# A change to a kernel

A Trainium2 kernel in Tile. Each change is traced through the code before it is run; then its result is given, and at the end why.

## The inputs

From the reference program:

~~~python
kernel_name = 'mk_conv_seq_d2_conv_nchw256_46142e'
def setup_inputs(seed: int = 0):
    np.random.seed(seed)
    _w = jnp.asarray
    def _rec_inputs():
        import jax
        import jax.numpy as jnp
        _gk = jax.random.key(seed)
        x = 7.22e-05 + 1 * jax.random.normal(jax.random.fold_in(_gk, 1), (8, 256, 64, 64), jnp.float32)
        return x
    x = _rec_inputs()
    def _L0_conv_setup():
        import jax, jax.numpy as jnp
        import numpy as np
        B, C, H, W = (8, 256, 64, 64)
        HEADS = 8
        R = 4
        EPS = 1e-06
        key = jax.random.key(seed)
        ks = jax.random.split(key, 6)
        s = lambda k, shape: jax.random.normal(k, shape, jnp.float32) * 0.02
        return {'x': jax.random.normal(ks[0], (B, C, H, W), jnp.float32), 'w_q': s(ks[1], (C, C)), 'w_kv': s(ks[2], (2 * C, C)), 'w_sr': s(ks[3], (C, C, R, R)), 'norm_g': jnp.ones((C,), jnp.float32), 'norm_b': jnp.zeros((C,), jnp.float32), 'w_out': s(ks[4], (C, C)), 'gamma_s': jnp.ones((1,), jnp.float32)}
    _L0_conv_all = _L0_conv_setup()
    _L0_conv_in = {k: v for k, v in _L0_conv_all.items() if k in ('w_q', 'w_kv', 'w_sr', 'norm_g', 'norm_b', 'w_out', 'gamma_s', )}
    del _L0_conv_all
    def _L1_conv_setup():
        import jax, jax.numpy as jnp
        import numpy as np
        DIM = 8
        ATT_EPS = 1e-15
        BN_EPS = 1e-06
        def _relu_linear_att(ms, H, W):
            B = ms.shape[0]
            d = DIM
            qkv = ms.reshape(B, -1, 3 * d, H * W).transpose(0, 1, 3, 2)
            q = jax.nn.relu(qkv[..., :d])
            k = jax.nn.relu(qkv[..., d:2 * d])
            v = qkv[..., 2 * d:]
            v = jnp.pad(v, ((0, 0), (0, 0), (0, 0), (0, 1)), constant_values=1.0)
            kv = jnp.einsum('bhnd,bhne->bhde', k, v)
            out = jnp.einsum('bhnd,bhde->bhne', q, kv)
            out = out[..., :-1] / (out[..., -1:] + ATT_EPS)
            return out.transpose(0, 1, 3, 2).reshape(B, -1, H, W)
        key = jax.random.key(seed)
        ks = jax.random.split(key, 6)
        B, C, H, W = (8, 256, 64, 64)
        td = 256
        return {'x': jax.random.normal(ks[0], (B, C, H, W), jnp.float32), 'w_qkv': jax.random.normal(ks[1], (3 * td, C), jnp.float32) * 0.05, 'w_dw': jax.random.normal(ks[2], (3 * td, 1, 5, 5), jnp.float32) * 0.05, 'w_pw': jax.random.normal(ks[3], (96, 8, 8), jnp.float32) * 0.05, 'w_proj': jax.random.normal(ks[4], (C, 2 * td), jnp.float32) * 0.05, 'bn_gamma': jnp.ones((C,), jnp.float32), 'bn_beta': jnp.zeros((C,), jnp.float32), 'bn_mean': jnp.zeros((C,), jnp.float32), 'bn_var': jnp.ones((C,), jnp.float32)}
    _L1_conv_all = _L1_conv_setup()
    _L1_conv_in = {k: v for k, v in _L1_conv_all.items() if k in ('w_qkv', 'w_dw', 'w_pw', 'w_proj', 'bn_gamma', 'bn_beta', 'bn_mean', 'bn_var', )}
    del _L1_conv_all
    return {
        "x": x,
        "L0_conv_w_q": _L0_conv_in["w_q"],
        "L0_conv_w_kv": _L0_conv_in["w_kv"],
        "L0_conv_w_sr": _L0_conv_in["w_sr"],
        "L0_conv_norm_g": _L0_conv_in["norm_g"],
        "L0_conv_norm_b": _L0_conv_in["norm_b"],
        "L0_conv_w_out": _L0_conv_in["w_out"],
        "L0_conv_gamma_s": _L0_conv_in["gamma_s"],
        "L1_conv_w_qkv": _L1_conv_in["w_qkv"],
        "L1_conv_w_dw": _L1_conv_in["w_dw"],
        "L1_conv_w_pw": _L1_conv_in["w_pw"],
        "L1_conv_w_proj": _L1_conv_in["w_proj"],
        "L1_conv_bn_gamma": _L1_conv_in["bn_gamma"],
        "L1_conv_bn_beta": _L1_conv_in["bn_beta"],
        "L1_conv_bn_mean": _L1_conv_in["bn_mean"],
        "L1_conv_bn_var": _L1_conv_in["bn_var"],
    }
~~~

## The kernel

This version passes the check below. Parts that the changes do not touch are left out, as marked.

~~~python
from contextlib import ExitStack
from types import SimpleNamespace
import concourse.bass as bass
import concourse.tile as tile
from concourse import mybir
from concourse._compat import with_exitstack
from concourse.masks import make_identity
F32 = mybir.dt.float32
AF = mybir.ActivationFunctionType
ALU = mybir.AluOpType
AX = mybir.AxisListType
P = 128
C = 256
HH = WW = 64
HW = HH * WW
R = 4
NB = HH // R
NK = NB * NB
HEADS = 8
D0 = C // HEADS
D1 = 8
NH = P // D1
KS = 5
QB = 512
NG = HW // QB
LN_EPS = 1e-6
BN_EPS = 1e-6
ATT_EPS = 1e-15
E_BUFS = 12
SUM_MAX = 1e17
INVERSE_MAX = 1e25
PW = WW + KS - 1
RS = 16
NS = HH // RS
BR = QB // WW
PE_TAPS = 6
@with_exitstack
def general(
    ctx: ExitStack,
    tc: tile.TileContext,
    x: bass.AP,
    w_sr: bass.AP,
# ... lines 43 to 53 left out
):
    nc = tc.nc
    B = x.shape[0]
    const = ctx.enter_context(tc.tile_pool(name="g_const", bufs=1))
    xpool = ctx.enter_context(tc.tile_pool(name="g_xpool", bufs=2))
    one = ctx.enter_context(tc.tile_pool(name="g_one", bufs=1))
    two = ctx.enter_context(tc.tile_pool(name="g_two", bufs=2))
    psum = ctx.enter_context(tc.tile_pool(name="g_psum", bufs=1, space=bass.MemoryType.PSUM))
    def bank(name):
        return psum.tile([P, 512], F32, tag="mm", name=name, bufs=4)
    def load_x(b):
        xt = xpool.tile([P, 2, HW], F32, tag="x", name=f"x_g")
        src = x[b].rearrange("(c p) n -> p c n", p=P)
        for i in range(4):
            n = HW // 4
            nc.sync.dma_start(xt[:, :, i * n : (i + 1) * n], src[:, :, i * n : (i + 1) * n])
        return xt
    def load(src, name):
        t = const.tile(list(src.shape), F32, tag=name, name=name)
        nc.sync.dma_start(t, src)
        return t
    wsr = const.tile([P, 2, R * R, C], F32, tag="wsr", name="wsr")
# ... lines 76 to 87 left out
    ident = const.tile([P, P], F32, tag="ident", name="ident")
    make_identity(nc, ident)
    mean_w = const.tile([P, P], F32, tag="mean_w", name="mean_w")
    nc.vector.memset(mean_w, 1.0 / C)
    mhalf = const.tile([P, 2], F32, tag="mhalf", name="mhalf")
    nc.vector.memset(mhalf, -0.5)
    wbd = const.tile([P, 6, P], F32, tag="wbd", name="wbd")
# ... lines 95 to 101 left out
    taps = list(range(KS * KS))
    dve_taps, pe_taps = taps[: len(taps) - PE_TAPS], taps[len(taps) - PE_TAPS :]
    wtap = const.tile([P, 2, PE_TAPS, P], F32, tag="wtap", name="wtap")
    for t in range(2):
        for i, tap in enumerate(pe_taps):
            nc.vector.tensor_scalar_mul(wtap[:, t, i], wbd[:, t], wdw[:, t, tap : tap + 1])
    bn = const.tile([P, 3, 2], F32, tag="bn", name="bn")
# ... lines 109 to 113 left out
    nc.vector.tensor_sub(shift, vec[:, 3], shift)
    def steps(todo):
        for _ in todo:
            pass
    def keys_values(b, xt, kk, vv):
        taps_x = xt.rearrange("p c (i r j s) -> p c i r j s", r=R, s=R, j=WW // R)
        xr = two.tile([P, 2, NK], F32, tag="e", name=f"xr_g", bufs=4)
        for oc in range(2):
            ps = bank(f"sr_g_{oc}")[:, :NK]
            n = 0
            for ci in range(2):
                for tap in range(R * R):
# ... lines 126 to 133 left out
                    if n % 8 == 0:
                        yield
            nc.scalar.copy(xr[:, oc], ps)
        mean = bank(f"mean_g")[:, :NK]
        for ci in range(2):
# ... lines 139 to 142 left out
        sq = two.tile([P, 2, NK], F32, tag="e", name=f"sq_g", bufs=4)
# ... lines 144 to 156 left out
        rstd = two.tile([P, 2, 2], F32, tag="rstd", name=f"rstd_g")
        nc.vector.tensor_scalar_add(rstd[:, 0], var[:, 0:2], LN_EPS)
        nc.gpsimd.tensor_tensor(rstd[:, 1], rstd[:, 0], mhalf, ALU.pow)
        wide = two.tile([P, 2, P], F32, tag="e", name=f"wide_g", bufs=4)
        nc.scalar.copy(wide, rstd[:, 1].unsqueeze(2).to_broadcast([P, 2, P]))
        yield
        rs = bank(f"rs_g")[:, :NK]
        for kc in range(2):
            nc.tensor.matmul(rs[:, kc * P : (kc + 1) * P], wide[:, kc], ident, start=True, stop=True)
        yield
        for ci in range(2):
# ... lines 168 to 172 left out
        for oc in range(2):
            ps = bank(f"k_g_{oc}")[:, :NK]
            for ci in range(2):
                nc.tensor.matmul(
                    ps, wkv[:, ci, oc * P : (oc + 1) * P], xr[:, ci], start=(ci == 0), stop=(ci == 1)
                )
            nc.scalar.copy(kk[:, oc], ps)
        yield
        for kc in range(2):
            ps = bank(f"v_g_{kc}")[:, :C]
            for ci in range(2):
                nc.tensor.matmul(
                    ps, xr[:, ci, kc * P : (kc + 1) * P], wkv[:, ci, C:], start=(ci == 0), stop=(ci == 1)
                )
            nc.scalar.copy(vv[:, kc], ps)
        yield
    def layer0(b, xt):
        kk = one.tile([P, 2, NK], F32, tag="kk", name=f"kk_g")
        vv = one.tile([P, 2, C], F32, tag="vv", name=f"vv_g")
        yield from keys_values(b, xt, kk, vv)
        def queries(g, c):
            ps = bank(f"q_g_{g}_{c}")
            for ci in range(2):
                nc.tensor.matmul(
                    ps,
                    wq[:, ci, c * P : (c + 1) * P],
                    xt[:, ci, g * QB : (g + 1) * QB],
                    start=(ci == 0),
                    stop=(ci == 1),
                )
            qs = two.tile([P, QB], F32, tag="q", name=f"q_g_{g}_{c}")
            nc.scalar.mul(qs, ps, D0**-0.5)
            return qs
        def scores(w):
            g, c, h, bp = w["at"]
            rows = slice(h * D0, (h + 1) * D0)
            u = f"g_{g}_{c}_{h}_{bp}"
            sc = psum.tile([P, 2, NK], F32, tag="sc", name=f"sc_{u}", bufs=2)
            for j in range(2):
                blk = 2 * bp + j
                nc.tensor.matmul(
                    sc[:, j], w["q"][rows, blk * P : (blk + 1) * P], kk[rows, c], start=True, stop=True
                )
            nmax = two.tile([P, 2], F32, tag="nmax", name=f"nmax_{u}")
            nc.vector.tensor_reduce(nmax, sc, AX.X, ALU.max, negate=True)
            w["e"] = two.tile([P, 2, NK], F32, tag="e", name=f"e_{u}", bufs=4)
            for j in range(2):
                nc.scalar.activation(
# ... lines 221 to 223 left out
                    bias=nmax[:, j : j + 1],
                    accum_out=w["sums"][:, 2 * bp + j, h : h + 1],
                )
        def turned(w):
            u = "_".join(map(str, w["at"]))
            pt = bank(f"et_g_{u}").rearrange("p (k j n) -> p k j n", k=2, j=2)
            for kc in range(2):
                for j in range(2):
                    nc.tensor.transpose(pt[:, kc, j], w["e"][:, j, kc * P : (kc + 1) * P], ident)
            w["et"] = two.tile([P, 2, 2, P], F32, tag="et", name=f"et_g_{u}", bufs=3)
            nc.scalar.copy(w["et"], pt)
        def valued(w):
            g, c, h, bp = w["at"]
            if h == bp == 0:
                w["group"]["av"] = psum.tile([P, 4, 4, D0], F32, tag="av", name=f"av_g_{g}_{c}")
# ... lines 239 to 248 left out
        def normed(w):
            u = f"g_{w['at'][0]}_{w['at'][1]}"
            rsum = two.tile([P, 4, 4], F32, tag="rsum", name=f"rsum_{u}")
            nc.vector.reciprocal(rsum, w["sums"])
            tok = two.tile([P, 4, 4, D0], F32, tag="tok", name=f"tok_{u}", bufs=3)
            nc.vector.tensor_tensor(
                tok, w["group"]["av"], rsum.unsqueeze(3).to_broadcast([P, 4, 4, D0]), ALU.mult
            )
            return tok
        def rows_again(g, c, tok):
            pt = bank(f"a_g_{g}_{c}")
            for blk in range(4):
                nc.tensor.transpose(
                    pt[:, blk * P : (blk + 1) * P], tok[:, blk].rearrange("p h d -> p (h d)"), ident
                )
            a = two.tile([P, QB], F32, tag="att", name=f"att_g_{g}_{c}")
            nc.scalar.copy(a, pt)
            return a
        def added(g, att):
            cols = slice(g * QB, (g + 1) * QB)
            for oc in range(2):
                ps = bank(f"o_g_{g}_{oc}")
                for c in range(2):
                    nc.tensor.matmul(
                        ps, wout[:, c, oc * P : (oc + 1) * P], att[c], start=(c == 0), stop=(c == 1)
                    )
                nc.vector.scalar_tensor_tensor(
                    xt[:, oc, cols], ps, gam[:, 0:1], xt[:, oc, cols], ALU.mult, ALU.add
                )
        order = [(g, c, h, bp) for g in range(HW // QB) for c in range(2) for h in range(4) for bp in range(2)]
        per = 8
        work, q, att, toks = {}, {0: queries(0, 0)}, {}, {}
        for n in range(len(order) + 6):
            if n < len(order):
                g, c, h, bp = order[n]
                if n % per == 0:
                    u = f"g_{g}_{c}"
                    sums = two.tile([P, 4, 4], F32, tag="sums", name=f"sums_{u}")
# ... lines 287 to 305 left out
    def qkv_strip(b, xt, chunk, s, made):
        u = f"g_{chunk}_{s}"
        st = two.tile([P, RS + 4, PW], F32, tag="strip", name=f"strip_{u}", bufs=4)
# ... lines 309 to 315 left out
        lo, hi = max(s * RS - 2, 0), min((s + 1) * RS + 2, HH)
        n_pieces = -(-(hi - lo) // BR)
        cuts = [lo + (hi - lo) * i // n_pieces for i in range(n_pieces + 1)]
        for r0, r1 in zip(cuts, cuts[1:]):
# ... lines 320 to 332 left out
            yield
    def tap_view(st, tap, row, rows):
        dy, dx = tap // KS, tap % KS
        return st[:, row + dy : row + dy + rows, dx : dx + WW]
    def depthwise(st, dw, chunk, which):
        for i, tap in enumerate(which):
            src, w = tap_view(st, tap, 0, RS), wdw[:, chunk, tap : tap + 1]
            if i == 0:
                nc.vector.tensor_scalar_mul(dw, src, w)
            else:
                nc.vector.scalar_tensor_tensor(dw, src, w, dw, ALU.mult, ALU.add)
            yield
    def inside(name, st, func):
        flat = two.tile([P, RS * WW], F32, tag="flat", name=name)
        nc.scalar.activation(
            flat.rearrange("p (r w) -> p r w", w=WW), st[:, 2 : RS + 2, 2 : PW - 2], func
        )
        return flat
    def kv_sums(b, t, s, strips, dws, sums, kvm):
        if s == 0:
            sums[t] = psum.tile([P, 2, C], F32, tag="kv", name=f"kv_g_{t}")
        kv = sums[t]
# ... lines 355 to 357 left out
        for i in range(n_tiles):
# ... lines 359 to 369 left out
            kt = two.tile([P, 2, P], F32, tag="kt", name=f"kt_{u}")
            nc.scalar.activation(kt, pt[:, :, 0], AF.Relu)
            vt = two.tile([P, 2, P + 1], F32, tag="vt", name=f"vt_{u}")
# ... lines 373 to 384 left out
        if s == NS - 1:
            for src in range(2):
                m = one.tile([P, P + NH], F32, tag=f"kvm{t}{src}", name=f"kvm_g_{t}_{src}")
# ... lines 388 to 391 left out
    def apply(b, s, xt, strips, dws, kvm):
# ... lines 393 to 410 left out
        for k in range(RS // BR):
            u = f"g_{s}_{k}"
            att = one.tile([P, 4, QB], F32, tag="att1", name=f"att1_{u}")
            tok = None
            for i in range(QB // P + 1):
                last, tok = tok, None
                if i < QB // P:
                    tok = two.tile([P, 2, 2, P], F32, tag="tok", name=f"tok1_{u}_{i}", bufs=3)
                    den = two.tile([P, 2, 2, 2, NH], F32, tag="den", name=f"den_{u}_{i}")
# ... lines 420 to 445 left out
            for oc in range(2):
# ... lines 447 to 451 left out
                y = two.tile([P, QB], F32, tag="y", name=f"y_{u}_{oc}")
# ... lines 453 to 458 left out
    def layer1(b, xt):
        jobs = [(2 * part + t, s, taps) for t in range(2) for s in range(NS) for part in (1, 2)]
        jobs += [(t, s, dve_taps) for s in range(NS) for t in range(2)]
        sums, kvm = {}, {}
        use, pace, ready, pair = iter(()), 1.0, [], []
        steps(qkv_strip(b, xt, *jobs[0][:2], ready))
        for n, (chunk, s, which) in enumerate(jobs):
            st = ready.pop()
            dw = two.tile([P, RS, WW], F32, tag="dw", name=f"dw_g_{chunk}_{s}", bufs=4)
# ... lines 468 to 489 left out
        for _ in use:
# ... lines 491 to 496 left out
def phase(dy, dx):
    return dy // 2 * 8 + dx // 2 * 4 + dy % 2 * 2 + dx % 2
@with_exitstack
def first_pass(ctx: ExitStack, tc: tile.TileContext, a, fine, planes, x2d, kvd, wtd):
    nc = tc.nc
    B = a.x.shape[0]
    const = ctx.enter_context(tc.tile_pool(name="const", bufs=1))
    xpool = ctx.enter_context(tc.tile_pool(name="xpool", bufs=2))
    two = ctx.enter_context(tc.tile_pool(name="two", bufs=2))
    psum = ctx.enter_context(tc.tile_pool(name="psum", bufs=1, space=bass.MemoryType.PSUM))
    def bank(name):
        return psum.tile([P, 512], F32, tag="mm", name=name, bufs=5)
    def load(src, name):
        t = const.tile(list(src.shape), F32, tag=name, name=name)
        nc.sync.dma_start(t, src)
        return t
    x_tiles = {}
    def load_x(b):
        x_tiles[b] = xpool.tile([P, 2, HW], F32, tag="x", name=f"x_{b}")
        src = a.xp[b].rearrange("(c p) n -> p c n", p=P)
        for s in range(NG):
            cols = slice(s * QB, (s + 1) * QB)
            nc.sync.dma_start(x_tiles[b][:, :, cols], src[:, :, cols])
# ... lines 520 to 528 left out
    ident = const.tile([P, P], F32, tag="ident", name="ident")
    make_identity(nc, ident)
    mean_w = const.tile([P, P], F32, tag="mean_w", name="mean_w")
    nc.vector.memset(mean_w, 1.0 / C)
    ones_w = const.tile([P, D0], F32, tag="ones_w", name="ones_w")
    nc.vector.memset(ones_w, 1.0)
    mhalf = const.tile([P, 2], F32, tag="mhalf", name="mhalf")
    nc.vector.memset(mhalf, -0.5)
    seen = const.tile([P, 4 * B * NG], F32, tag="seen", name="seen")
    vt = const.tile([P, 4, 2, 4, D0 + 1], F32, tag="vt", name="vt")
    nc.gpsimd.memset(vt[:, :, :, :, D0:], 1.0)
    kva = const.tile([P, 2, D0 + 1], F32, tag="kva", name="kva")
    def conv_weights():
        for j in (2, 4, 3, 5, 0, 1):
            n = 6 if j >= 2 else 4
            wd = two.tile([P, 16, 6, 16], F32, tag="wd", name=f"wd_{j}", bufs=1)
# ... lines 545 to 547 left out
            for i in range(8):
                w = two.tile([P, 2, 6 * 16, D1], F32, tag="wb", name=f"wb_{j}_{i}", bufs=1)
# ... lines 550 to 559 left out
    def keys_values(b):
        xt = x_tiles[b]
        ln = lambda name: two.tile([P, 2, NK], F32, tag="ln", name=f"{name}_{b}", bufs=3)
        xr = ln("xr")
        ps = psum.tile([P, QB], F32, tag="sr", name=f"sr_{b}").rearrange("p (o k) -> p o k", o=2)
        taps = sorted((phase(dy, dx), dy * R + dx) for dy in range(R) for dx in range(R))
        for f, tap in taps:
            w = two.tile([P, 2, C], F32, tag="wsr", name=f"wsr_{b}_{f}", bufs=4)
# ... lines 568 to 599 left out
        rstd = two.tile([P, 2, 2], F32, tag="rstd", name=f"rstd_{b}")
# ... lines 601 to 614 left out
        kk = two.tile([P, 2, NK], F32, tag="kk", name=f"kk_{b}")
        vv = two.tile([P, 2, C], F32, tag="vv", name=f"vv_{b}")
        kks[b], vvs[b] = kk, vv
        for oc in range(2):
            ps = bank(f"k_{b}_{oc}")[:, :NK]
            for ci in range(2):
                nc.tensor.matmul(
                    ps, wkv[:, ci, oc * P : (oc + 1) * P], xr[:, ci], start=(ci == 0), stop=(ci == 1)
                )
            nc.scalar.copy(kk[:, oc], ps)
        yield
        for kc in range(2):
            ps = bank(f"v_{b}_{kc}")[:, :C]
            for ci in range(2):
                nc.tensor.matmul(
                    ps, xr[:, ci, kc * P : (kc + 1) * P], wkv[:, ci, C:], start=(ci == 0), stop=(ci == 1)
                )
            nc.scalar.copy(vv[:, kc], ps)
        yield
    def queries(b, s, c):
        ps = bank(f"q_{b}_{s}_{c}")
        for ci in range(2):
            nc.tensor.matmul(
                ps,
                wq[:, ci, c * P : (c + 1) * P],
                x_tiles[b][:, ci, s * QB : (s + 1) * QB],
                start=(ci == 0),
                stop=(ci == 1),
            )
        qs = two.tile([P, QB], F32, tag="q", name=f"q_{b}_{s}_{c}")
        nc.scalar.copy(qs, ps)
        return qs
    def scores(b, s, c, kc, qs):
        scs = [bank(f"sc_{b}_{s}_{c}_{kc}_{h}") for h in range(4)]
        for h in range(4):
            rows = slice(h * D0, (h + 1) * D0)
            nc.tensor.matmul(
                scs[h], kks[b][rows, c, kc * P : (kc + 1) * P], qs[rows], start=True, stop=True
            )
        es = []
        for h in range(4):
            e = two.tile([P, QB], F32, tag="e", name=f"e_{b}_{s}_{c}_{kc}_{h}", bufs=E_BUFS)
            nc.scalar.activation(e, scs[h], AF.Exp, scale=D0**-0.5)
            es.append(e)
        return es
    sums, flats, stages = {}, {}, {}
    def valued(b, s, c, kc, es):
        if kc == 0:
            sums["av"] = psum.tile([P, QB], F32, tag="av", name=f"av_{b}_{s}_{c}")
        for h in range(4):
            cols = slice(h * D0, (h + 1) * D0)
            nc.tensor.matmul(
                sums["av"][cols],
                vvs[b][:, kc, c * P + h * D0 : c * P + (h + 1) * D0],
                es[h],
                start=(kc == 0),
                stop=(kc == 1),
            )
    def joined(es0, es1):
        for h in range(4):
            nc.gpsimd.tensor_tensor(es0[h], es0[h], es1[h], ALU.add)
    def counted(b, s, c, es):
        sums["den"] = psum.tile([P, QB], F32, tag="den", name=f"den_{b}_{s}_{c}")
        for h in range(4):
            nc.tensor.matmul(sums["den"][h * D0 : (h + 1) * D0], ones_w, es[h], start=True, stop=True)
    def normed(b, s, c):
        av, den = sums["av"], sums["den"]
        i = 2 * ((b * NG + s) * 2 + c)
        att = two.tile([P, QB], F32, tag="att", name=f"att_{b}_{s}_{c}", bufs=4)
        r = two.tile([P, QB], F32, tag="rden", name=f"rden_{b}_{s}_{c}")
        nc.scalar.copy(att, av)
        nc.vector.reciprocal(r, den)
        nc.vector.tensor_mul(att, att, r)
        nc.scalar.activation(den, den, AF.Copy, accum_out=seen[:, i : i + 1])
        nc.scalar.activation(den, r, AF.Copy, accum_out=seen[:, i + 1 : i + 2])
        return att
    def added(b, s, att, oc):
        xt, cols = x_tiles[b], slice(s * QB, (s + 1) * QB)
        ps = bank(f"o_{b}_{s}_{oc}")
        for c in range(2):
            nc.tensor.matmul(ps, wout[:, c, oc * P : (oc + 1) * P], att[c], start=(c == 0), stop=(c == 1))
        nc.vector.scalar_tensor_tensor(
            xt[:, oc, cols], ps, gam[:, 0:1], xt[:, oc, cols], ALU.mult, ALU.add
        )
        nc.sync.dma_start(x2d[b][oc * P : (oc + 1) * P, cols], xt[:, oc, cols])
    def new_stage(b, s):
        st = two.tile([P, 6, 2, NB + 1, NB + 1], F32, tag="stage", name=f"stage_{b}_{s}")
        row, col = (0 if s // 4 else NB), (0 if s // 2 % 2 else NB)
        v = st.rearrange("p j f y x -> p (j f) y x")
        nc.gpsimd.memset(v[:, :, row], 0.0)
        nc.gpsimd.memset(v[:, :, :, col], 0.0)
        return st
    def interior(st, s):
        y, x = s // 4, s // 2 % 2
        return st[:, :, :, y : y + NB, x : x + NB]
    def qkv(b, s, st, j):
        ps = bank(f"qkv_{b}_{s}_{j}")
        for ci in range(2):
            nc.tensor.matmul(
                ps,
                wqkv[:, ci, j * P : (j + 1) * P],
                x_tiles[b][:, ci, s * QB : (s + 1) * QB],
                start=(ci == 0),
                stop=(ci == 1),
            )
        dst, src = interior(st, s)[:, j], ps.rearrange("p (f y x) -> p f y x", f=2, y=NB)
        if j < 2:
            nc.scalar.copy(dst, src)
        else:
            if j == 2:
                flats[b, s] = two.tile([P, 4, QB], F32, tag="flat", name=f"flat_{b}_{s}", bufs=1)
            flat = flats[b, s][:, j - 2]
            if j % 2:
                nc.vector.tensor_copy(flat, ps)
            else:
                nc.scalar.copy(flat, ps)
            nc.vector.tensor_copy(dst, flat.rearrange("p (f y x) -> p f y x", f=2, y=NB))
        cls, al = s // 2, s % 2
        nc.sync.dma_start(
# ... lines 734 to 737 left out
    def turned(b, s, i):
        pt = bank(f"kvt_{b}_{s}_{i}").rearrange("p (j d) -> p j d", j=4)
        for j in range(4):
            nc.tensor.transpose(pt[:, j], flats[b, s][:, j, i * P : (i + 1) * P], ident)
        if i == 0:
            kts[b, s] = two.tile([P, 4, 2, P], F32, tag="kt", name=f"kt_{b}_{s}", bufs=1)
        nc.scalar.activation(kts[b, s][:, i], pt[:, 0:2], AF.Relu)
        nc.vector.tensor_copy(vt[:, i, :, :, :D0], pt[:, 2:4].rearrange("p t (j d) -> p t j d", j=4))
    def summed(b, s):
        kt = kts.pop((b, s))
        kv = bank(f"kv_{b}_{s}")[:, : 2 * (D0 + 1)].rearrange("p (t e) -> p t e", t=2)
        for i in range(4):
            for t in range(2):
                for j in range(4):
                    cols = slice(j * D0, (j + 1) * D0)
                    nc.tensor.matmul(
                        kv[cols, t],
                        kt[:, i, t, cols],
                        vt[:, i, t, j],
                        start=(i == t == 0),
                        stop=(i == 3),
                        skip_group_check=True,
                    )
        if s == 0:
            nc.vector.tensor_copy(kva, kv)
        else:
            nc.vector.tensor_add(kva, kva, kv)
        if s == NG - 1:
            m = two.tile([P, 2, P + NH], F32, tag="kvm", name=f"kvm_{b}", bufs=1)
            spread_sums(nc, m, msk, kva)
            nc.sync.dma_start(kvd[b], m)
    weights = conv_weights()
    for _ in keys_values(0):
        pass
    load_x(1)
    order = [(b, s, c, kc) for b in range(B) for s in range(NG) for c in range(2) for kc in range(2)]
    q, es, att, fill = {0: queries(0, 0, 0)}, {}, {}, []
    ahead = iter(())
    def after(b, s):
        def make_out(oc):
            return lambda: added(b, s, [att[b, s, 0], att[b, s, 1]], oc)
        def make_qkv(j):
            def go():
                if j == 2:
                    stages[b, s] = new_stage(b, s)
                qkv(b, s, stages[b, s], j)
            return go
        def make_turned(i):
            return lambda: turned(b, s, i)
# ... lines 787 to 792 left out
        ]
    n_all = len(order)
    for n in range(n_all + 7):
        m = n - 1
# ... lines 797 to 799 left out
        if 0 <= m < n_all:
            valued(*order[m], es[m])
            if order[m][3] == 1:
                counted(*order[m][:3], es.pop(m - 1))
                es.pop(m)
                att[order[m][:3]] = normed(*order[m][:3])
        if n < n_all and kc == 1:
            joined(es[n - 1], es[n])
        if n >= 10 and (n - 10) % 4 == 0:
            summed((n - 10) // 4 // NG, (n - 10) // 4 % NG)
        if n < n_all and kc == 0 and n + 2 < n_all:
            q.pop(n // 2 - 1, None)
            q[n // 2 + 1] = queries(*order[n + 2][:3])
        if n >= 6 and (n - 6) % 4 == 0 and (n - 6) // 4 < B * NG:
            fill += after((n - 6) // 4 // NG, (n - 6) // 4 % NG)
        next(weights, None)
        if n < n_all:
            b, at = n // 32, n % 32
            if b + 1 < B:
                if at == 10 and b > 0:
                    load_x(b + 1)
                if at == 12:
                    ahead = keys_values(b + 1)
                if 12 <= at < 20:
                    next(ahead)
                    next(ahead)
                elif at >= 20:
                    next(ahead, None)
        if fill:
            for f in fill.pop(0):
                f()
    for _ in weights:
        pass
    both = const.tile([P, 2], F32, tag="both", name="both")
    nc.vector.tensor_reduce(both, seen.rearrange("p (n k) -> p k n", k=2), AX.X, ALU.add)
    total = bank("total")[:, :2]
    nc.tensor.matmul(total, mean_w, both, start=True, stop=True)
    fits = const.tile([P, 4], F32, tag="fits", name="fits")
    nc.vector.tensor_scalar(fits[:, 0:1], total[:, 0:1], SUM_MAX / C, None, ALU.is_le)
# ... lines 839 to 841 left out
def spread_sums(nc, m, msk, kva):
    for t in range(m.shape[1]):
        nc.vector.tensor_tensor(
            m[:, t, :P].rearrange("p (j e) -> p j e", e=D0),
            msk.rearrange("p (j e) -> p j e", e=D0),
            kva[:, t : t + 1, :D0].to_broadcast([P, 4, D0]),
            ALU.mult,
        )
        nc.vector.tensor_scalar_mul(m[:, t, P:], msk[:, ::D1], kva[:, t, D0:])
@with_exitstack
def second_pass(ctx: ExitStack, tc: tile.TileContext, a, planes, wtd, repd):
    nc = tc.nc
    B = a.x.shape[0]
    const = ctx.enter_context(tc.tile_pool(name="const2", bufs=1))
    two = ctx.enter_context(tc.tile_pool(name="two2", bufs=2))
    psum = ctx.enter_context(tc.tile_pool(name="psum2", bufs=1, space=bass.MemoryType.PSUM))
    def bank(name):
        return psum.tile([P, 512], F32, tag="mm", name=name, bufs=7)
    units = [(t, k, b) for t in range(2) for k in range(4) for b in range(B)]
    wt, data, cells = {}, {}, {}
    def load_weights(u, src):
        t, k, b = units[u]
        w = two.tile([P, 4, 6 * P], F32, tag="w", name=f"w_{t}_{k}_{src}", bufs=4)
        nc.sync.dma_start(w, wtd[2 + 2 * src + t][:, 4 * k : 4 * k + 4])
        wt[t, k, src] = w
    def load_data(u, src):
        t, k, b = units[u]
        d = two.tile([P, 4, (NB + 1) ** 2], F32, tag="d", name=f"d_{u}_{src}", bufs=6)
        nc.sync.dma_start(d, planes[b, 2 + 2 * src + t][4 * k : 4 * k + 4].rearrange("g p e -> p g e"))
        data[u, src] = d.rearrange("p g (y x) -> p g y x", x=NB + 1)
    def paired(u, src):
        d = data.pop((u, src))
        c = two.tile([P, 3, 4, (NB + 1) * NB // 2], F32, tag="c", name=f"c_{u}_{src}", bufs=3)
        v = c.rearrange("p n g (y x) -> p n g y x", x=NB // 2)
        d0, d1, d2 = (d[:, :, :, i : i + NB - 1 : 2] for i in range(3))
        nc.vector.tensor_sub(v[:, 0], d0, d1)
        nc.vector.tensor_sub(v[:, 1], d2, d1)
        nc.gpsimd.tensor_copy(v[:, 2], d1)
        cells[u, src] = c
    for src in range(2):
        load_weights(0, src)
        load_data(0, src)
    msk = const.tile([P, D0], F32, tag="msk", name="msk")
    nc.sync.dma_start(msk, a.mask4)
    rep_w = const.tile([P, P], F32, tag="rep_w", name="rep_w")
    nc.sync.dma_start(rep_w, a.replicate)
    vts = []
    for i in range(2):
        vts.append(const.tile([P, 2, 16, D0 + 1], F32, tag=f"vt{i}", name=f"vt{i}"))
        nc.gpsimd.memset(vts[i][:, :, :, D0:], 1.0)
    load_data(1, 0)
    load_data(1, 1)
    made, state = {}, {}
    def convolve(u, src):
        t, k, b = units[u]
        c, w = cells.pop((u, src)), wt[t, k, src]
        ps = [bank(f"cv_{u}_{src}_{i}") for i in range(3)]
        for g in range(4):
            for i in range(3):
                for da in range(2):
                    n = 2 * da + i if i < 2 else 4 + da
                    nc.tensor.matmul(
                        ps[i][:, g * P : (g + 1) * P],
                        c[:, i, g, da * (NB // 2) : da * (NB // 2) + P],
                        w[:, g, n * P : (n + 1) * P],
                        start=(da == 0),
                        stop=(da == 1),
                    )
        both = two.tile([P, QB], F32, tag="both", name=f"both_{u}_{src}")
        nc.scalar.copy(both, ps[2])
        if src == 0:
            made[u] = (two.tile([P, 2, 16, D0], F32, tag="kt", name=f"kt_{u}"), vts[u % 2])
        split = lambda ap: ap.rearrange("p (g f o) -> p g f o", g=4, f=16)
        for i in range(2):
            dst = made[u][src][:, i, :, :D0].rearrange("p f (g o) -> p g f o", g=4)
            if src == 0:
                s = two.tile([P, QB], F32, tag="s", name=f"s_{u}_{i}", bufs=3)
                nc.vector.tensor_add(s, ps[i], both)
                nc.scalar.activation(dst, split(s), AF.Relu)
            else:
                nc.vector.tensor_add(dst, split(ps[i]), split(both))
    def summed(u):
        kt, vt = made.pop(u)
        kv = psum.tile([P, QB], F32, tag="kv", name=f"kv_{u}")[:, : D0 + 1]
        for i in range(32):
            cols = slice(i % 4 * D0, (i % 4 + 1) * D0)
            nc.tensor.matmul(
                kv[cols], kt[:, i // 16, i % 16], vt[:, i // 16, i % 16], start=(i < 4), stop=(i >= 28)
            )
        m = two.tile([P, D0 + 4], F32, tag="m", name=f"m_{u}")
        nc.vector.tensor_mul(m[:, :D0], msk, kv[:, :D0])
        nc.vector.tensor_scalar_mul(m[:, D0:], msk[:, ::D1], kv[:, D0:])
        state["m"] = (u, m)
    def replicated():
        u, m = state.pop("m")
        t, k, b = units[u]
        ps = bank(f"rep_{u}")[:, : D0 + 4]
        nc.tensor.matmul(ps, rep_w, m, start=True, stop=True)
        r = two.tile([P, D0 + 4], F32, tag="rep", name=f"rep_{u}")
        nc.scalar.copy(r, ps)
        nc.sync.dma_start(repd[b, t][k], r)
    paired(0, 0)
    paired(0, 1)
    for u in range(len(units)):
        for src in range(2):
            convolve(u, src)
            if u + 2 < len(units):
                load_data(u + 2, src)
            if u + 1 < len(units):
                paired(u + 1, src)
            if units[u][2] == 4 and u + 8 < len(units):
                load_weights(u + 4, src)
            if u > 0:
                if src == 0:
                    summed(u - 1)
                else:
                    replicated()
    summed(len(units) - 1)
    replicated()
@with_exitstack
def third_pass(ctx: ExitStack, tc: tile.TileContext, a, planes, x2d, kvd, wtd, repd, out):
    nc = tc.nc
    B = a.x.shape[0]
    const = ctx.enter_context(tc.tile_pool(name="const3", bufs=1))
    two = ctx.enter_context(tc.tile_pool(name="two3", bufs=2))
    psum = ctx.enter_context(tc.tile_pool(name="psum3", bufs=1, space=bass.MemoryType.PSUM))
    def bank(name):
        return psum.tile([P, 512], F32, tag="mm", name=name, bufs=8)
    wt, data, reps, kvms = {}, {}, {}, {}
    units = [(b, half) for b in range(B) for half in range(2)]
    def load_data(u, i):
        b, half = units[u]
        t, k = i // 4, i % 4
        d = two.tile([P, 4, 9 * (NB + 1)], F32, tag="d", name=f"d_{b}_{half}_{t}_{k}", bufs=5)
        at = 8 * (NB + 1) * half
        nc.sync.dma_start(
            d, planes[b, t][4 * k : 4 * k + 4, :, at : at + 9 * (NB + 1)].rearrange("g p e -> p g e")
        )
        data[u, i] = d.rearrange("p g (y x) -> p g y x", x=NB + 1)
    def load_sums(b):
        kvms[b] = two.tile([P, 2, P + NH], F32, tag="kvm", name=f"kvm_{b}")
        nc.sync.dma_start(kvms[b], kvd[b])
        reps[b] = two.tile([P, 2, 4, D0 + 4], F32, tag="reps", name=f"reps_{b}")
        for t in range(2):
            nc.sync.dma_start(reps[b][:, t], repd[b, t].rearrange("k p n -> p k n"))
    for i in range(8):
        if i < 4:
            load_data(0, i)
        w = const.tile([P, 4, 512], F32, tag=f"w{i}", name=f"w{i}")
        nc.sync.dma_start(w, wtd[i // 4][:, 4 * (i % 4) : 4 * (i % 4) + 4])
        wt[i] = w
        if i == 0:
            load_sums(0)
            pix = const.tile([P, 16], F32, tag="pix", name="pix")
            nc.sync.dma_start(pix, a.pixel)
    vec = const.tile([P, 6, 2], F32, tag="vec", name="vec")
    nc.sync.dma_start(vec, a.vecs)
    wproj = const.tile([P, 4, C], F32, tag="wproj", name="wproj")
    nc.sync.dma_start(wproj, a.w_proj)
    ident = const.tile([P, P], F32, tag="ident", name="ident")
    make_identity(nc, ident)
    mhalf = const.tile([P, 2], F32, tag="mhalf", name="mhalf")
    nc.vector.memset(mhalf, -0.5)
    bn = const.tile([P, 3, 2], F32, tag="bn", name="bn")
# ... lines 1006 to 1012 left out
    def scaled(u):
        b, half = units[u]
        tok = two.tile([P, 16, 2, P], F32, tag="tok", name=f"tok_{b}_{half}")
        toks[u] = tok
        def convolved(i):
            t, k = i // 4, i % 4
            d = data.pop((u, i))
            ps = bank(f"cv_{b}_{half}_{i}")
            for g in range(4):
                for n in range(4):
                    da, db = n // 2, n % 2
                    nc.tensor.matmul(
                        ps[:, g * P : (g + 1) * P].rearrange("p (y x) -> p y x", x=NB),
                        wt[i][:, g, n * P : (n + 1) * P],
                        d[:, g, da : da + 8, db : db + NB],
                        start=(n == 0),
                        stop=(n == 3),
# ... lines 1030 to 1032 left out
            q = two.tile([P, 4, P], F32, tag="qg", name=f"qg_{b}_{half}_{i}", bufs=3)
            nc.scalar.activation(q, ps.rearrange("p (g n) -> p g n", g=4), AF.Relu)
            bd = two.tile([P, 4, P + 16], F32, tag="bd", name=f"bd_{b}_{half}_{i}", bufs=3)
            rep = reps[b][:, t, k]
# ... lines 1037 to 1052 left out
        def applied(i, q, bd):
            t, k = i // 4, i % 4
            den = two.tile([P, 2, 4, 16], F32, tag="deng", name=f"deng_{b}_{half}_{i}")
            pns = []
            for j in range(2):
                pn = bank(f"ng_{b}_{half}_{i}_{j}").rearrange("p (h n) -> p h n", h=2)
                for h in range(2):
                    nc.tensor.matmul(
                        pn[:, h, : P + 16], q[:, 2 * j + h], bd[:, 2 * j + h], start=True, stop=True
                    )
                nc.vector.tensor_scalar_add(den[:, 0, 2 * j : 2 * j + 2], pn[:, :, P : P + 16], ATT_EPS)
                pns.append(pn)
            nc.vector.reciprocal(den[:, 1], den[:, 0])
            for j in range(2):
# ... lines 1067 to 1072 left out
                )
        last = None
        for i in range(8):
            now = yield from convolved(i)
            if i + 4 < 8:
                load_data(u, i + 4)
            elif u + 1 < len(units):
                load_data(u + 1, i - 4)
            if last is not None:
                applied(i - 1, *last)
            last = now
            yield
        applied(7, *last)
        yield
    def projected(u):
        b, half = units[u]
        kvm, tok = kvms[b], toks[u]
        at = 8 * (NB + 1) * half
        dst = out[b].rearrange("(c p) n -> p c n", p=P)
        y = two.tile([P, 2, HW // 2], F32, tag="y", name=f"y_{b}_{half}", bufs=1)
        yv = y.rearrange("p c (y a i x b j) -> p c a b i j y x", y=8, a=2, i=2, x=NB, b=2, j=2)
        def loads(cls):
            raw = two.tile([P, 2, 4, 8 * (NB + 1)], F32, tag="raw", name=f"raw_{b}_{half}_{cls}")
            lo = (NB + 1) * (cls // 2) + at
            for t in range(2):
                nc.sync.dma_start(
                    raw[:, t],
                    planes[b, t].rearrange("g (k i f) e -> g k i f e", k=4, i=D1)[
                        :, cls, :, :, lo : lo + 8 * (NB + 1)
                    ],
                )
            xs = two.tile([P, 2, 4, P], F32, tag="xs", name=f"xs_{b}_{half}_{cls}")
# ... lines 1105 to 1112 left out
        def flat(cls, raw):
            q = two.tile([P, 2, 4, P], F32, tag="q", name=f"q_{b}_{half}_{cls}")
            col = cls % 2
            src = raw.rearrange("p t f (y x) -> p t f y x", x=NB + 1)
            for t in range(2):
                nc.scalar.activation(
                    q[:, t].rearrange("p f (y x) -> p f y x", x=NB),
                    src[:, t, :, :, col : col + NB],
                    AF.Relu,
                )
            return q
        def applied(cls, f, q):
            u = f"{b}_{half}_{cls}_{f}"
            den = two.tile([P, 2, 2, NH], F32, tag="den", name=f"den_{u}")
            pn = bank(f"n_{u}").rearrange("p (t n) -> p t n", t=2)
            for t in range(2):
                nc.tensor.matmul(pn[:, t, : P + NH], q[:, t, f], kvm[:, t], start=True, stop=True)
            nc.vector.tensor_scalar_add(den[:, 0], pn[:, :, P : P + NH], ATT_EPS)
            nc.vector.reciprocal(den[:, 1], den[:, 0])
            tr = two.tile([P, 2, P], F32, tag="tokr", name=f"tokr_{u}", bufs=3)
# ... lines 1133 to 1139 left out
        def turned(cls, f, tr, att):
            pa = bank(f"at_{b}_{half}_{cls}_{f}").rearrange("p (c n) -> p c n", c=4)
            for t in range(2):
                nc.tensor.transpose(pa[:, t], tr[:, t], ident)
                nc.tensor.transpose(pa[:, 2 + t], tok[:, 4 * cls + f, t], ident)
            nc.scalar.copy(att[:, :, f], pa)
        def proj(cls, att, xs, oc):
            u = f"{b}_{half}_{cls}_{oc}"
# ... lines 1148 to 1156 left out
            z = two.tile([P, 4, P], F32, tag="z", name=f"z_{u}")
# ... lines 1158 to 1170 left out
            if cls == 3:
                cols = slice(half * (HW // 2), (half + 1) * (HW // 2))
                nc.sync.dma_start(dst[:, oc, cols], y[:, oc])
        got = {0: loads(0)}
        flats = {0: flat(0, got[0][0])}
        yield
        jobs, last = [], None
        for cls in range(4):
            att = two.tile([P, 4, 4, P], F32, tag="att", name=f"att_{b}_{half}_{cls}")
            for f in range(4):
                tr = applied(cls, f, flats[cls])
                yield
                if jobs:
                    jobs.pop(0)()
                    yield
                if last is not None:
                    turned(*last)
                    yield
                last = (cls, f, tr, att)
                if f == 0 and cls > 0:
                    p, xs = cls - 1, got.pop(cls - 1)[1]
                    jobs = [lambda p=p, xs=xs, att=was, oc=oc: proj(p, att, xs, oc) for oc in range(2)]
                if f == 1 and cls < 3:
                    got[cls + 1] = loads(cls + 1)
                if f == 2 and cls < 3:
                    flats[cls + 1] = flat(cls + 1, got[cls + 1][0])
            was = att
        turned(*last)
        yield
        yield
        xs = got.pop(3)[1]
        for oc in range(2):
            proj(3, was, xs, oc)
            yield
    for _ in scaled(0):
        pass
    for u in range(len(units)):
        ahead = iter(())
        if u + 1 < len(units):
# ... lines 1210 to 1213 left out
        for _ in projected(u):
# ... lines 1215 to 1218 left out
        for _ in ahead:
# ... lines 1220 to 1222 left out
def kernel_body(ctx: ExitStack, tc: tile.TileContext, a, out):
    nc = tc.nc
    B = a.x.shape[0]
    flag = ctx.enter_context(tc.tile_pool(name="flag", bufs=1))
    fine = flag.tile([P, 1], mybir.dt.int32, tag="fine", name="fine")
    dram = ctx.enter_context(tc.tile_pool(name="dram", bufs=1, space=bass.MemoryType.DRAM))
    def scratch(name, shape):
        return dram.tile(shape, F32, tag=name, name=name)
# ... lines 1231 to 1247 left out
    def place(big, small, d):
        return 4 * d + (small if big else 2 + small)
# ... lines 1250 to 1259 left out
def _layout(np, a):
    def rows(m):
        m = m.reshape((m.shape[0] // P, P) + m.shape[1:])
        return np.ascontiguousarray(np.swapaxes(m, 0, 1))
    def by_part(m):
        m = m.reshape((C // D1, 3, D1) + m.shape[1:])
        return np.swapaxes(m, 0, 1).reshape((3 * C,) + m.shape[3:])
# ... lines 1267 to 1278 left out
    return {
# ... lines 1280 to 1294 left out
        "mask4": np.tile(np.kron(np.eye(4, dtype=np.float32), np.ones((D1, D1), np.float32)), (4, 1)),
        "replicate": np.tile(np.eye(D1, dtype=np.float32), (NH, R * R)),
        "pixel": np.kron(np.eye(R * R, dtype=np.float32), np.ones((D1, 1), np.float32)),
    }
def build(arrays, out_shape):
    import concourse.bacc as _bacc
    nc = _bacc.Bacc("TRN2", target_bir_lowering=False, num_devices=1, dynamic_dma_scratch_size=1024)
    args = {
        n: nc.dram_tensor(f"in_{n}_dram", a.shape, mybir.dt.from_np(a.dtype), kind="ExternalInput").ap()
        for n, a in arrays.items()
    }
    out = nc.dram_tensor("out_0_dram", out_shape, F32, kind="ExternalOutput").ap()
    with tile.TileContext(nc) as tc:
        kernel_body(tc, SimpleNamespace(**args), out)
    return nc
def kernel(**inputs):
    import numpy as np
    from concourse.bass_utils import run_bass_kernel_spmd
    arrays = _layout(np, {n: np.asarray(v) for n, v in inputs.items()})
    nc = build(arrays, arrays["x"].shape)
    r = run_bass_kernel_spmd(nc, [{f"in_{n}_dram": a for n, a in arrays.items()}], core_ids=[0])
    return r.results[0]["out_0_dram"].reshape(inputs["x"].shape)
~~~

## The check

Each version is built for the chip and then run in the instruction-level simulator with its race detector on. The run must end, and the outputs must be finite and agree with the reference within bounds. A version can fail by a data race, a semaphore race, a deadlock, NaN or inf, wrong values, a read of memory that it has not written, or a refusal by the build. The simulator fills memory that was never written with NaN and refuses most reads of bytes that still belong to an earlier tile. Tile gives a tile its slot at its first write; tiles of one tag take their slots in the order in which the code first writes them, while other ready work may be reordered; a deadlock over slots is found when the kernel is built.

## Change 1, to the kernel above

~~~diff
--- before.py
+++ after.py
@@ -27,6 +27,7 @@
 BN_EPS = 1e-6
 ATT_EPS = 1e-15
 E_BUFS = 12
+AFTER = mybir.DependencyInfo(mybir.DependencyClass.Sync, mybir.DependencyReason.DATA)
 SUM_MAX = 1e17
 INVERSE_MAX = 1e25
 PW = WW + KS - 1
@@ -856,7 +857,7 @@
     two = ctx.enter_context(tc.tile_pool(name="two2", bufs=2))
     psum = ctx.enter_context(tc.tile_pool(name="psum2", bufs=1, space=bass.MemoryType.PSUM))
     def bank(name):
-        return psum.tile([P, 512], F32, tag="mm", name=name, bufs=7)
+        return psum.tile([P, 512], F32, tag="mm", name=name, bufs=6)
     units = [(t, k, b) for t in range(2) for k in range(4) for b in range(B)]
     wt, data, cells = {}, {}, {}
     def load_weights(u, src):
@@ -891,38 +892,60 @@
         nc.gpsimd.memset(vts[i][:, :, :, D0:], 1.0)
     load_data(1, 0)
     load_data(1, 1)
-    made, state = {}, {}
-    def convolve(u, src):
+    made = {}
+    def convolve(u):
         t, k, b = units[u]
-        c, w = cells.pop((u, src)), wt[t, k, src]
-        ps = [bank(f"cv_{u}_{src}_{i}") for i in range(3)]
-        for g in range(4):
-            for i in range(3):
-                for da in range(2):
-                    n = 2 * da + i if i < 2 else 4 + da
-                    nc.tensor.matmul(
-                        ps[i][:, g * P : (g + 1) * P],
-                        c[:, i, g, da * (NB // 2) : da * (NB // 2) + P],
-                        w[:, g, n * P : (n + 1) * P],
-                        start=(da == 0),
-                        stop=(da == 1),
-                    )
-        both = two.tile([P, QB], F32, tag="both", name=f"both_{u}_{src}")
-        nc.scalar.copy(both, ps[2])
-        if src == 0:
-            made[u] = (two.tile([P, 2, 16, D0], F32, tag="kt", name=f"kt_{u}"), vts[u % 2])
+        c = [cells.pop((u, src)) for src in range(2)]
+        banks, last = {}, {}
+        for step in range(6):
+            now = []
+            for r in range(2):
+                src, i = (step // 3 + r) % 2, 2 - step % 3
+                if step < 3:
+                    banks[src, i] = bank(f"cv_{u}_{src}_{i}")
+                now.append((r, src, i))
+            for g in range(4):
+                for whole in (True, False):
+                    for r, src, i in now:
+                        da = r if whole else 1 - r
+                        n = 2 * da + i if i < 2 else 4 + da
+                        lo, width = (0, P) if whole else (64 * da, 64)
+                        for m in range(2):
+                            at = da * (NB // 2) + 64 * m
+                            ins = nc.tensor.matmul(
+                                banks[src, i][64 * m : 64 * m + 64, g * P + lo : g * P + lo + width],
+                                c[src][64 * r : 64 * r + 64, i, g, at : at + 64],
+                                wt[t, k, src][64 * r : 64 * r + 64, g, n * P + lo : n * P + lo + width],
+                                start=(step < 3 and g == 0 and whole),
+                                stop=(step >= 3 and g == 3 and not whole),
+                                skip_group_check=True,
+                            ).ins
+                            if step < 3:
+                                last[src, i, m] = ins
+                            elif g == 0 and whole:
+                                for p in range(2):
+                                    tc.add_manual_dep(ins, last[src, i, p].name, AFTER, reason="rows of a bank")
+            yield
+        kt = two.tile([P, 2, 16, D0], F32, tag="kt", name=f"kt_{u}")
+        made[u] = (kt, vts[u % 2])
         split = lambda ap: ap.rearrange("p (g f o) -> p g f o", g=4, f=16)
-        for i in range(2):
-            dst = made[u][src][:, i, :, :D0].rearrange("p f (g o) -> p g f o", g=4)
-            if src == 0:
-                s = two.tile([P, QB], F32, tag="s", name=f"s_{u}_{i}", bufs=3)
-                nc.vector.tensor_add(s, ps[i], both)
-                nc.scalar.activation(dst, split(s), AF.Relu)
-            else:
-                nc.vector.tensor_add(dst, split(ps[i]), split(both))
+        both = []
+        for src in range(2):
+            both.append(two.tile([P, QB], F32, tag="both", name=f"both_{u}_{src}", bufs=4))
+            nc.scalar.copy(both[src], banks[src, 2])
+        for i in (1, 0):
+            for src in range(2):
+                dst = made[u][src][:, i, :, :D0].rearrange("p f (g o) -> p g f o", g=4)
+                if src == 0:
+                    s = two.tile([P, QB], F32, tag="s", name=f"s_{u}_{i}", bufs=3)
+                    nc.vector.tensor_add(s, banks[src, i], both[src])
+                    nc.scalar.activation(dst, split(s), AF.Relu)
+                else:
+                    nc.vector.tensor_add(dst, split(banks[src, i]), split(both[src]))
+        yield
     def summed(u):
         kt, vt = made.pop(u)
-        kv = psum.tile([P, QB], F32, tag="kv", name=f"kv_{u}")[:, : D0 + 1]
+        kv = psum.tile([P, QB], F32, tag="kv", name=f"kv_{u}", bufs=2)[:, : D0 + 1]
         for i in range(32):
             cols = slice(i % 4 * D0, (i % 4 + 1) * D0)
             nc.tensor.matmul(
@@ -931,33 +954,39 @@
         m = two.tile([P, D0 + 4], F32, tag="m", name=f"m_{u}")
         nc.vector.tensor_mul(m[:, :D0], msk, kv[:, :D0])
         nc.vector.tensor_scalar_mul(m[:, D0:], msk[:, ::D1], kv[:, D0:])
-        state["m"] = (u, m)
-    def replicated():
-        u, m = state.pop("m")
+        return m
+    def replicated(u, m):
         t, k, b = units[u]
-        ps = bank(f"rep_{u}")[:, : D0 + 4]
-        nc.tensor.matmul(ps, rep_w, m, start=True, stop=True)
+        ps = psum.tile([P, QB], F32, tag="kv", name=f"rep_{u}", bufs=2)[:, : D0 + 4]
+        for j in range(4):
+            cols = slice(j * D0, (j + 1) * D0)
+            nc.tensor.matmul(ps[cols], rep_w[:, cols], m, start=True, stop=True)
         r = two.tile([P, D0 + 4], F32, tag="rep", name=f"rep_{u}")
         nc.scalar.copy(r, ps)
         nc.sync.dma_start(repd[b, t][k], r)
     paired(0, 0)
     paired(0, 1)
-    for u in range(len(units)):
-        for src in range(2):
-            convolve(u, src)
-            if u + 2 < len(units):
-                load_data(u + 2, src)
-            if u + 1 < len(units):
-                paired(u + 1, src)
-            if units[u][2] == 4 and u + 8 < len(units):
-                load_weights(u + 4, src)
-            if u > 0:
-                if src == 0:
-                    summed(u - 1)
-                else:
-                    replicated()
-    summed(len(units) - 1)
-    replicated()
+    sums = {}
+    for u in range(len(units) + 2):
+        if u < len(units):
+            for src in range(2):
+                if u + 2 < len(units):
+                    load_data(u + 2, src)
+                if units[u][2] == 4 and u + 8 < len(units):
+                    load_weights(u + 4, src)
+            steps = convolve(u)
+            for step in range(3):
+                next(steps)
+        if u > 1:
+            replicated(u - 2, sums.pop(u - 2))
+        if 0 < u <= len(units):
+            sums[u - 1] = summed(u - 1)
+        if u < len(units):
+            for _ in steps:
+                pass
+            for src in range(2):
+                if u + 1 < len(units):
+                    paired(u + 1, src)
 @with_exitstack
 def third_pass(ctx: ExitStack, tc: tile.TileContext, a, planes, x2d, kvd, wtd, repd, out):
     nc = tc.nc
~~~

### Trace

1. The diff, hunk by hunk.
 - New module name `AFTER`, a `Sync` dependency info.
 - `bank` in `second_pass`: tag "mm" goes from 7 to 6 PSUM slots.
 - `convolve(u)` becomes a generator over both `src`. It splits each 128-row, 128-column matmul into 64-row tiles `r` and 64-partition output tiles `m`, drops some column halves, uses one `start` per bank half, and adds manual edges. Drains come after all six steps; tag "both" has 4 slots.
 - `summed`: tag "kv" gets 2 PSUM slots and the function returns `m`.
 - `replicated`: output from tag "kv", four matmuls of 32 columns.
 - Main loop: 66 trips, with `replicated(u - 2)` and `summed(u - 1)` between steps 2 and 3.

2. Space. PSUM is 6 + 2 = 8 tiles of 2 KiB, exactly the eight banks. In SBUF, "both" grows by 2 x 2048 = 4096 bytes. The pool's visible per-partition sum is w 49152, d 27744, c 19584, both 8192, kt 8192, s 6144, m and rep 576, consts about 9088: about 128.7 KB, far under about 208 KiB. Both fit.

3. Operand shapes. `at = da*8 + 64*m` has maximum 8 + 64 = 72, so the slice ends at 136, the last extent of `c` (17 x 8). Weights: `n*P + lo + width` at n = 5, lo = 64, width 64 ends at 768 = 6*P. Both operands start at partition 64r and the output at 64m, which agree with a 64-row, 64-column tile. All are in bounds and match.

4. Do the dropped products hold nonzero weights? Row tile r = 0 multiplies da = 0 over columns 0..127 and da = 1 over columns 64..127. Tile r = 1 multiplies da = 1 over 0..127 and da = 0 over 0..63. Skipped: (r0, da 1, columns 0..63) and (r1, da 0, columns 64..127). Partitions are `(k i f)` with k = 4, as `loads` shows, and k is indexed by `cls = s // 2`, so partitions 0..63 are input phases with dy//2 = 0 and 64..127 those with dy//2 = 1. `interior` stores the first at rows 0..15 and the second at rows 1..16. Cell Y therefore holds block Y's dy 0,1 and block Y-1's dy 2,3, relative rows 0,1 and -2,-1. Cell Y+1 holds relative rows 4,5 (lower half) and 2,3 (upper half). A 5-tap filter at output dy reads dy-2..dy+2: outputs 0,1 never read 4,5, and outputs 2,3 never read -2,-1. With columns `(f o)`, f = 16, phase order puts dy//2 = 0 in columns 0..63. The skipped blocks are then exactly the unreachable ones. `paired` combines only x, leaving this intact. The lines of `conv_weights` that fill the blocks are left out; the printed `phase` and the shape `6 * 16, D1` agree with this order.

5. Accumulation flags. Bank (0,2), step 0: at g = 0, whole, r = 0, the m = 0 matmul starts and clears bits over the bank on quadrants 0,1; m = 1 does so on quadrants 2,3. The narrow matmul then adds on columns 64..127. At g = 1 `start` is False; its bits are clear, so columns 128..255 are overwritten and set, then added to. At g = 3 likewise up to 511. Step 3 adds r = 1 everywhere with `start` False. Could a second start erase a partial sum? No: the condition contains `step < 3 and g == 0 and whole`, met once per bank and m. The Trainium skill's PSUM page says a clear bit gives an overwrite, so no stale data is added. `skip_group_check=True` stands on every one of these calls.

6. Could two row tiles write one bank at once? Step 0: r0 to (0,2), r1 to (1,2). Step 1: (0,1),(1,1). Step 2: (0,0),(1,0). Step 3: r0 to (1,2), r1 to (0,2), and steps 4 and 5 likewise swapped. Inside a step the two row tiles use distinct banks. Between step 0 and step 3 a bank changes row tile, which PE queue order does not cover: the skill's PSUM page warns that different row tiles must be synchronized by software. At step 3, g = 0, whole, each of the two m matmuls gets `tc.add_manual_dep(ins, last[src, i, p].name, AFTER, ...)` for p = 0 and 1. `last` was overwritten to the final g = 3 narrow matmuls, and matmuls complete in program order, so both edges cover all earlier writes. The later g follow these on PE in the same bank. The edge carries `Sync`, so it calls for a wait rather than mere order.

7. Is that edge reversed or cyclic? The target is an already emitted instruction and the later one is passed as object; read as "ins depends on the named one" it is acyclic. The name is taken from a matmul of the same generator, filled in steps 0..2 before step 3 reads it. No missing key: (src, i, p) has all 12 entries by then.

8. Bank reuse across units. Unit u+1 first writes (0,2),(1,2),(0,1)... in the same order over six slots. Each slot frees after its drain: `nc.scalar.copy(both[src], banks[src, 2])` or a VectorE add, which waits on the last matmul. The row tile change is therefore behind a real completion. VectorE adds read one PSUM and one SBUF input.

9. "kv" slots: trip 1 kv_0; trip 2 rep_0, kv_1; trip 3 rep_1, kv_2; alternating. rep_0 needs m_0, made in trip 1 from kv_0; kv_1 takes kv_0's slot after its two VectorE reads. Last: trip 64 rep_62, kv_63; trip 65 rep_63. No cycle. `replicated` writes partitions 32j from `rep_w[:, cols]`, all 128 rows covered, the same product as before.

10. SBUF lifetimes. c: units 0's two tiles plus c_{1,0} fill three slots; c_{1,1} waits for one of unit 0's two tiles, whose reads were all emitted earlier. `vts[u % 2]` is read by `summed(u)` in trip u+1 and rewritten in trip u+2. kt has two slots, read one trip later. `m_{u-1}` lives one trip, two slots. All close.

11. Generator count: three `next` calls run steps 0..2; `for _ in steps` runs 3..5 and the drains, before `paired` of the next unit. Every pop has its entry.

12. Weighing. No fault follows from the printed lines. The riskiest access is the second row tile's entry into a bank at step 3, closed by the `AFTER` edge to both final writes; next is the dropped blocks, resting on phase-ordered columns. The forecast is a pass, with residual risk in values and in how that edge is realized.

Verdict before the run: it passes the check (chance of passing: 77 in 100).

### Result

The version failed with a data race.

~~~text
PsumBankConflict: PSUM bank conflict (core 0): PE WRITE(cv_0_0_2_16692) and the earlier PE WRITE(cv_0_0_2_16692) both use PSUM bank 0, partitions 0-31, and nothing orders them: the earlier instruction is PE instruction #7568 and engine PE is only synchronized with PE instructions through #7553. PSUM collision: two Tensor Engine matmuls from different row tiles (stationary operands at SBUF partitions 0 and 64, tiling mode 64x64) write the same PSUM bank quadrant (partitions 0-63 and 0-63) without ordering. The PE array runs different row tiles of one tiling mode concurrently; on trn2 this is NRT error 1004 (PSUM_COLLISION) at 4 or more fp32 columns per matmul and silently wrong sums at 1-2 columns.
Prior Instruction I-16722 :  PE Matmult out=[dt.float32@cv_0_0_2_16692_set+448:[[512, 64], [1, 64]]] in=[dt.float32@w_0_0_0_16660_set+3008:[[3072, 64], [1, 64]], dt.float32@c_0_0_16680_set+1504:[[1632, 64], [1, 64]]] start_tensor_calc=False stop_tensor_calc=False tile_size=(64, 64) tile_position=(0, 0) 
Current Instruction I-16796 :  PE Matmult out=[dt.float32@cv_0_0_2_16692_set:[[512, 64], [1, 128]]] in=[dt.float32@w_0_0_0_16660_set+197248:[[3072, 64], [1, 128]], dt.float32@c_0_0_16680_set+105544:[[1632, 64], [1, 64]]] start_tensor_calc=False stop_tensor_calc=False tile_size=(64, 64) tile_position=(64, 0) 
~~~

## Trying a fix

Step 6 names the hazard and steps 6 and 7 wrongly close it. The prior write, offset +448 of `cv_0_0_2` from position (0, 0), is the g = 3 narrow matmul of step 0, stored as `last[0, 2, 0]`; the current one, position (64, 0), opens step 3. The `AFTER` edge names that pair, yet no PE wait covers #7568, only #7553. A repair needs a wait through another engine.

~~~diff
--- before.py
+++ after.py
@@ -28,5 +28,4 @@
 ATT_EPS = 1e-15
 E_BUFS = 12
-AFTER = mybir.DependencyInfo(mybir.DependencyClass.Sync, mybir.DependencyReason.DATA)
 SUM_MAX = 1e17
 INVERSE_MAX = 1e25
@@ -897,5 +896,5 @@
         t, k, b = units[u]
         c = [cells.pop((u, src)) for src in range(2)]
-        banks, last = {}, {}
+        banks = {}
         for step in range(6):
             now = []
@@ -913,5 +912,5 @@
                         for m in range(2):
                             at = da * (NB // 2) + 64 * m
-                            ins = nc.tensor.matmul(
+                            nc.tensor.matmul(
                                 banks[src, i][64 * m : 64 * m + 64, g * P + lo : g * P + lo + width],
                                 c[src][64 * r : 64 * r + 64, i, g, at : at + 64],
@@ -920,10 +919,9 @@
                                 stop=(step >= 3 and g == 3 and not whole),
                                 skip_group_check=True,
-                            ).ins
-                            if step < 3:
-                                last[src, i, m] = ins
-                            elif g == 0 and whole:
-                                for p in range(2):
-                                    tc.add_manual_dep(ins, last[src, i, p].name, AFTER, reason="rows of a bank")
+                            )
+            if step < 3:
+                for r, src, i in now:
+                    held = two.tile([P, 8], F32, tag="held", name=f"held_{u}_{src}_{i}", bufs=6)
+                    nc.vector.tensor_copy(held, banks[src, i][:, 63::64])
             yield
         kt = two.tile([P, 2, 16, D0], F32, tag="kt", name=f"kt_{u}")
~~~

After its first row tile, each bank is read by VectorE at columns 63, 127 up to 511, on all partitions, so the read touches every last narrow product. The second row tile overwrites those columns and must wait for VectorE, which waited for PE. PSUM stays at eight banks and "held" adds under 1 KB. The risks are a refusal to read a bank between its start and stop, and wrong values in the dropped blocks, which the race had hidden. Chance of passing: 80 in 100.

The patched version passed the check.

The pass confirms that six VectorE reads per unit order each bank's row tiles and that the dropped blocks keep the values. This cures the fault in the simulator, though the patched version was not run on a chip. It gives up the direct PE handover. "The second row tile overwrites those columns" is false: with `start` False it adds. "A repair needs a wait through another engine" is too strong: separate banks, drained in turn, also avoid the collision. The current write does not open step 3 either: it is the third matmul of that step in code order, after two at positions (0, 0) and (0, 64) into the bank of `cv_0_1_2`, and it is the first of the second row tile there.

## Why change 1 failed

The deciding rule is the one that step 6 cites: TensorE writes from different row tiles of one tiling mode to one bank quadrant need synchronization by software. Tile by itself gives two TensorE accesses to one tile only queue order when no other engine's access to that bank is traced between them. Before the change every convolution matmul used all 128 rows, so a bank never changed row tile.

Chip harm is unclear: the message names error 1004, yet the Trainium skill's TensorE page has matmuls start and complete in program order, and 69 matmuls lie between this pair in code order.

The trace in hindsight. Step 6 found the exact place and then closed it wrongly: "The edge carries `Sync`, so it calls for a wait rather than mere order." Nothing printed establishes that a class name becomes a semaphore wait when both ends are `nc.tensor.matmul(...)`. That both ends sit on one engine, while r swaps between step 0 and step 3, was visible before the run and should have left the closure open.

Step 6 also cited in-order completion to let the final matmul cover earlier ones. That covers only the producer side and does not make a wait. The read in the patched version adds the missing wait through VectorE.

Step 7 chose the edge's direction by "read as" and tested only for a cycle and a missing key; it never asked whether any wait resulted. Step 12 then named the same edge as the closing line. Steps 4 and 5, on the dropped blocks and the flags, hold, and the values of the patched version agree with them.

To carry over. When TensorE matmuls from different row tiles of one tiling mode write one PSUM bank quadrant, look for a completion wait or an explicit drain between them, for example a wait through another engine's access to the bytes that both write, or give each row tile its own bank. Do not count a manual PE-to-PE edge as a wait because of its class name alone.
